# A change to a kernel

A Trainium2 kernel in raw Bass. Each change is traced through the code before it is run; then its result is given, and at the end why.

## The inputs

From the reference program:

~~~python
kernel_name = 'mk_sandwich_d1_jaxref_r2_0fa37c'
~~~

The reference program's inputs, by name, type and shape:

~~~text
L0_attn_x: float32 [1, 8192, 512]
L0_attn_in_proj_w: float32 [512, 1024]
L0_attn_in_proj_b: float32 [1024]
L0_attn_conv_w: float32 [512, 1, 3]
L0_attn_conv_b: float32 [512]
L0_attn_logit_a: float32 [512]
L0_attn_ssm_b: float32 [512]
L0_attn_ssm_c: float32 [512]
L0_attn_ssm_d: float32 [512]
L0_attn_out_proj_w: float32 [512, 512]
L0_attn_out_proj_b: float32 [512]
L0_attn_ln_w: float32 [512]
L0_attn_ln_b: float32 [512]
L0_ffn_W1: float32 [2048, 512]
L0_ffn_b1: float32 [2048]
L0_ffn_W2: float32 [512, 2048]
L0_ffn_b2: float32 [512]
~~~

## The kernel

This version passes the check below. Parts that the changes do not touch are left out, as marked.

~~~python
from contextlib import ExitStack
import concourse.bass as bass
from concourse import mybir
P = 128
D = 512
TT = 512
NB = TT // P
KC = D // P
LAG = 4
X_SLOTS = 4
G_SLOTS = 5
H_SLOTS = 6
# ... lines 13 to 23 left out
BIN, CW, CB, LA, SB, SC, SD, B1 = 0, 8, 20, 24, 28, 32, 36, 40
NPAR = 56
RAW_SLOTS = 4
# ... lines 27 to 43 left out
ORDER = ([(W1_CHUNK, i) for i in range(8)] + [(W2_CHUNK, i) for i in range(4)] + [(W1_CHUNK, i) for i in range(8, 12)]
         + [(W2_CHUNK, i) for i in range(4, 9)] + [(W1_CHUNK, i) for i in range(12, 16)]
         + [(W2_CHUNK, i) for i in range(9, 16)])
N_KEPT, N_RING = 16, 20
# ... lines 48 to 50 left out
def run(items):
    for _, work in sorted(items, key=lambda item: item[0]):
        work()
def spread(at, step, works):
    return [(at + step * i, w) for i, w in enumerate(works)]
def build(nc, x, w_in, w_out, w1t, w2t, params, rows, out):
    T = x.shape[0]
    NT = T // TT
    FF = w1t.shape[1]
# ... lines 60 to 66 left out
    w_out_d = w_out.rearrange("(k p) n -> p k n", p=P)
    w1_d = w1t.rearrange("(k p) (q n) -> q p k n", p=P, n=512)
# ... lines 69 to 72 left out
    with ExitStack() as ctx:
        def sb(name, shape, dt=F32):
            return ctx.enter_context(nc.sbuf_tensor(name, shape, dt))
        def sem(name):
            return ctx.enter_context(nc.semaphore(name))
# ... lines 78 to 86 left out
        par = sb("par", [P, NPAR])
        xs = sb("xs", [P, X_SLOTS, NB, D])
        xn = sb("xn", [P, D])
        tp = sb("tp", [P, T_SLOTS, 2, D], F16)
        hb = sb("hb", [P, NB, D])
# ... lines 92 to 96 left out
        yb = sb("yb", [P, KC, TT])
# ... lines 98 to 104 left out
        wo_raw = x3T[:, :, :].rearrange("p k t -> p (k t)").bitcast(F32).rearrange("p (k n) -> p k n", k=KC)
        w1_raw = [ring[:, 0:4, :], ring[:, 4:8, :], xs[:, X_SLOTS - 1], ring[:, 8:12, :]]
        w2_raw = [ring[:, 8:12, :], wo_raw]
# ... lines 108 to 112 left out
        rsc = sb("rsc", [P, 3, NB])
        c0 = sb("c0", [P, 4, NB])
# ... lines 115 to 119 left out
        ones = sb("ones", [P, P])
        wmax = sb("wmax", [P, 8])
        wrow = sb("wrow", [P, 4])
        sig = sb("sig", [P, 1])
        inv_sig = sb("inv_sig", [P, 1])
        bu_sig = sb("bu_sig", [P, KC])
# ... lines 126 to 131 left out
        thr = sb("thr", [P, 2])
        thr_s = sb("thr_s", [P, 2])
        misc = [ctx.enter_context(nc.psum_tensor(f"misc{i}", [P, 512], F32)) for i in range(2)]
        f1b = [ctx.enter_context(nc.psum_tensor(f"f1b{i}", [P, 512], F32)) for i in range(2)]
        f2b = [ctx.enter_context(nc.psum_tensor(f"f2b{i}", [P, 512], F32)) for i in range(NB)]
        x_in = [sem(f"x_in{i}") for i in range(X_SLOTS)]
        x0_in = [sem(f"x0_in{j}") for j in range(NB)]
        par_in, wout_in, row_in = sem("par_in"), sem("wout_in"), sem("row_in")
        win_in = [sem(f"win_in{k}") for k in range(KC)]
        w1_in = [sem(f"w1_in{q}") for q in range(4)]
        w2_in = [sem(f"w2_in{i}") for i in range(4)]
        ring_in = [sem(f"ring_in{i}") for i in range(RAW_SLOTS)]
        pair_in = [sem(f"pair_in{i}") for i in range(2)]
        out_st = [sem(f"out_st{i}") for i in range(NB)]
        const_ok, prep, pmx, pm1 = sem("const_ok"), sem("prep"), sem("pmx"), sem("pm1")
        win_h, win_l, wo_h, wo_l = sem("win_h"), sem("win_l"), sem("wo_h"), sem("wo_l")
        abs_ok = [sem("abs_ok_act"), sem("abs_ok_dve")]
        thr_ok, thr_mm, sign_ok, w_ok = sem("thr_ok"), sem("thr_mm"), sem("sign_ok"), sem("w_ok")
        par_ok, tanh_ok, b1_mm = sem("par_ok"), sem("tanh_ok"), sem("b1_mm")
        bn_ok = [sem(f"bn_ok{i}") for i in range(5)]
# ... lines 152 to 157 stand in the diff
        tap1, tap0, tap2, scan_ok, carry_ok, dv_ok, y_ok, sy_ok, u_mm, g_ok, ghi_ok, glo_ok = (
            sem("tap1"), sem("tap0"), sem("tap2"), sem("scan_ok"), sem("carry_ok"), sem("dv_ok"),
            sem("y_ok"), sem("sy_ok"), sem("u_mm"), sem("g_ok"), sem("ghi_ok"), sem("glo_ok"))
        res_ok, resb_ok, o_mm, h_ok, a1_ok, a2_ok, x1_ok, n3_ok, x3_hi, x3_lo = (
            sem("res_ok"), sem("resb_ok"), sem("o_mm"), sem("h_ok"), sem("a1_ok"), sem("a2_ok"),
            sem("x1_ok"), sem("n3_ok"), sem("x3_hi"), sem("x3_lo"))
        f2_sum, fin_last, xc_ok = sem("f2_sum"), sem("fin_last"), sem("xc_ok")
        f1_mm, gelu_ok, hh_ok, hl_ok, f2_mm, f_ok, fn_ok, fin_ok = (
            sem("f1_mm"), sem("gelu_ok"), sem("hh_ok"), sem("hl_ok"), sem("f2_mm"), sem("f_ok"),
# ... lines 167 to 173 stand in the diff
            groups += [("o", c, j) for j in range(NB)] if c is not None else []
            groups += [("v", n, b) for b in range(KC)] if n is not None else []
        misc_no = {g: i for i, g in enumerate(groups)}
        reader = {"u": g_ok, "v": v_ok, "o": h_ok}
# ... lines 178 to 182 left out
        block_no = {b: i for i, b in enumerate(blocks)}
        def wait_transposed(eng, m):
            eng.wait_ge(transposed[m % T_SLOTS], 16 * (m // T_SLOTS + 1))
        def wait_tile(eng, kind, t):
# ... lines 187 to 203 stand in the diff
            return bn[:, ln, :, :]
        def chunk_dst(o):
            kind, i = ORDER[o]
            return w1[:, i % KC, (i // KC) * 512:(i // KC + 1) * 512] if kind == W1_CHUNK else w2[:, i, :]
        def chunk_src(o):
            kind, i = ORDER[o]
            return w1_d[i // KC][:, i % KC, :] if kind == W1_CHUNK else w2_d[i // 4][:, i % 4, :]
        def chunk_raw(o):
            kind, i = ORDER[o]
# ... lines 213 to 226 left out
        def _(sp):
            def load_x(t):
                if t >= X_SLOTS:
                    sp.wait_ge(fin_ok, NB * (t - X_SLOTS + 1))
                if t == X_SLOTS - 2:
                    sp.wait_ge(win_l, 2 * KC)
# ... lines 233 to 241 stand in the diff
                    sp.wait_ge(abs_ok[0], 2 + i - 1)
                sp.dma_start(dst, w2_d[group]).then_inc(w2_in[i], 16)
            def reload(o):
                if o < N_RING:
                    sp.wait_ge(w_ok, o - RAW_SLOTS + 1)
                    done = ring_in[o % RAW_SLOTS]
                else:
                    if o == N_RING + 1:
                        sp.wait_ge(w_ok, place[W2_CHUNK, 3] + 1)
                    elif o > N_RING + 1:
                        sp.wait_ge(w_ok, o - 1)
                    done = pair_in[(o - N_RING) % 2]
# ... lines 254 to 260 left out
            def transpose(kind, t, j):
                if kind == "t1":
                    dst, split = x1T[:, t % 2], x1_lo
                    if t > 1 and j == 0:
                        sp.wait_ge(u_mm, KC * (t - 1))
                else:
                    dst, split = x3T_of(t), x3_lo
# ... lines 268 to 277 left out
            def transposes(kind, t):
                for j in range(NB):
                    transpose(kind, t, j)
            sp.dma_start(par[:, :], params).then_inc(par_in, 16)
            for j in range(NB):
                sp.dma_start(xs[:, 0, j, :], x_d[0, :, j, :]).then_inc(x0_in[j], 16)
            for k in range(KC):
# ... lines 285 to 300 stand in the diff
            load_x(3)
            reload(N_RING + 2)
            transposes("t1", 3)
# ... lines 304 to 318 left out
                store(NT - 1, j)
            for j in range(NB):
                sp.wait_ge(out_st[j], 16 * NT)
# ... lines 322 to 334 stand in the diff
                return bank(kind, t, i)
            def in_proj(kind, t, b, done):
# ... lines 337 to 343 stand in the diff
                c0_, s_ = (D if kind == "v" else 0) + b * P, t % 2
                for k in range(KC):
                    wh, wl = win_hi[:, k, c0_:c0_ + P], win_lo[:, k, c0_:c0_ + P]
                    if (kind, t, b) == ("v", 0, 0):
                        pe.wait_ge(win_l, k + 1)
                    pe.matmul(o[:, :], wh, x1T[:, s_, k, :], start=k == 0, stop=False)
                    pe.matmul(o[:, :], wh, x1T[:, s_, KC + k, :], start=False, stop=False)
                    mm = pe.matmul(o[:, :], wl, x1T[:, s_, k, :], start=False, stop=k == KC - 1)
                mm.then_inc(done, 1)
            def o(c, j):
                out_ = take("o", c, j)
                js = slice(j * P, (j + 1) * P)
                for k in range(KC):
                    pe.wait_ge(glo_ok, KC * c + k + 1)
                    pe.matmul(out_[:, :], g_hi[:, k, js], wo_hi[:, k, :], start=k == 0, stop=False)
                    pe.matmul(out_[:, :], g_hi[:, k, js], wo_lo[:, k, :], start=False, stop=False)
                    mm = pe.matmul(out_[:, :], g_lo[:, k, js], wo_hi[:, k, :], start=False, stop=k == KC - 1)
                mm.then_inc(o_mm, 1)
# ... lines 362 to 367 stand in the diff
                        js = slice(j * P, (j + 1) * P)
                        pe.matmul(outs[j][:, :], g_hi[:, k, js], wo_hi[:, k, :], start=k == 0, stop=False)
                        pe.matmul(outs[j][:, :], g_hi[:, k, js], wo_lo[:, k, :], start=False, stop=False)
                        mm = pe.matmul(outs[j][:, :], g_lo[:, k, js], wo_hi[:, k, :], start=False, stop=k == KC - 1)
                        if k == KC - 1:
                            mm.then_inc(o_mm, 1)
            def f1(t, j):
# ... lines 375 to 380 stand in the diff
                    pe.wait_ge(gelu_ok, i - 1)
                b, src = f1b[i % 2], x3T_of(t)
                for k in range(KC):
# ... lines 384 to 387 left out
            def f2_last():
                for q in range(NB):
                    for j in range(FC - LAG, FC):
# ... lines 391 to 393 left out
                        pe.matmul(f2b[q][:, :], h_hi[:, i % H_SLOTS, qs], w2[:, j, :], start=False, stop=False)
                        mm = pe.matmul(f2b[q][:, :], h_lo[:, i % H_SLOTS, qs], w2[:, j, :], start=False, stop=j == FC - 1)
                    mm.then_inc(f2_sum, 1)
            def f2(t, j):
# ... lines 398 to 403 stand in the diff
                for q in range(NB):
                    qs = slice(q * P, (q + 1) * P)
                    pe.matmul(f2b[q][:, :], h_hi[:, i % H_SLOTS, qs], w2[:, j, :], start=j == 0, stop=False)
                    mm = pe.matmul(f2b[q][:, :], h_lo[:, i % H_SLOTS, qs], w2[:, j, :], start=False, stop=j == FC - 1)
                mm.then_inc(f2_mm, 1)
            def warm(n):
                for _ in range(n):
# ... lines 411 to 449 stand in the diff
                    for j in range(half(s)):
                        f1(fa, j)
                        if j >= LAG:
# ... lines 453 to 459 stand in the diff
                if c is not None and s < NT:
                    for j in range(NB):
# ... lines 462 to 483 left out
        def _(ve_):
            chain = [0]
            def link(ins):
                ins.then_inc(prep, 1)
                chain[0] += 1
                ve_.wait_ge(prep, chain[0])
# ... lines 490 to 493 left out
            def aggr(ln, t, j):
                ve_.wait_ge(bn_ok[ln], NB * t + j + 1)
                if t > 0:
                    ve_.wait_ge(rs_ok[ln], t)
                ve_.bn_aggr(mean_var(ln)[:, j, :], raw_stats(ln)[:, j, :]).then_inc(mv_ok[ln], 1)
# ... lines 499 to 524 left out
            def x_stats(n, j):
                if n == 0:
                    ve_.wait_ge(x0_in[j], 16)
                elif j == 0:
                    ve_.wait_ge(x_in[n % X_SLOTS], 16 * (n // X_SLOTS + (1 if n % X_SLOTS else 0)))
                stats(0, n, j, xs[:, n % X_SLOTS, j, :])
            def ln1(n, at=0.0):
                def st(j):
                    x_stats(n, j)
                return (spread(at, .01, [lambda j=j: st(j) for j in range(NB)])
                        + spread(at + .04, .001, [lambda j=j: aggr(0, n, j) for j in range(NB)]))
            def taps(c, b, first):
                i = KC * c + b
                if first:
# ... lines 539 to 543 left out
                    src, w, done = v[:, c % 2, b, 0:TT], par[:, CW + b:CW + b + 1], tap0
                else:
# ... lines 546 to 550 left out
                    src, w, done = v[:, c % 2, b, 2:TT + 2], par[:, CW + 8 + b:CW + 9 + b], tap2
                dst = vl[:, b, :]
                ve_.scalar_tensor_tensor(out=dst, in0=src, scalar=w, in1=dst,
                                         op0=ALU.mult, op1=ALU.add).then_inc(done, 1)
            def scan(c, b):
                i = KC * c + b
                ve_.wait_ge(tap2, i + 1)
                ve_.wait_ge(dv_ok, i + 1)
                if c > 0:
                    ve_.wait_ge(carry_ok, i - KC + 1)
                ve_.tensor_tensor_scan(out=vl[:, b, :], data0=a_par[:, b:b + 1].to_broadcast([P, TT]),
                                       data1=vl[:, b, :],
                                       initial=carry[:, b:b + 1] if c > 0 else 0.0,
                                       op0=ALU.mult, op1=ALU.add).then_inc(scan_ok, 1)
            def y(c, b):
                i = KC * c + b
                ve_.wait_ge(scan_ok, i + 1)
                ve_.wait_ge(dv_ok, i + 1)
                dst = yb[:, b, :]
                ve_.scalar_tensor_tensor(out=dst, in0=vl[:, b, :], scalar=cb_par[:, b:b + 1], in1=dst,
                                         op0=ALU.mult, op1=ALU.add).then_inc(y_ok, 1)
# ... lines 572 to 578 left out
            def gate(c, b):
                i = KC * c + b
                ve_.wait_ge(sy_ok, i + 1)
                ve_.wait_ge(u_mm, i + 1)
                dst = yb[:, b, :]
                ve_.scalar_tensor_tensor(out=dst, in0=bank("u", c, b)[:, :], scalar=bu_sig[:, b:b + 1], in1=dst,
                                         op0=ALU.add, op1=ALU.mult).then_inc(g_ok, 1)
            def gate_lo(c, b):
                ve_.wait_ge(ghi_ok, KC * c + b + 1)
                ve_.tensor_tensor(g_lo[:, b, :], yb[:, b, :], g_hi[:, b, :].bitcast(F32),
                                  ALU.subtract).then_inc(glo_ok, 1)
            def t_lo(kind, t, j):
                src, ok, done = (xn_of(t, j), x1_hi, x1_lo) if kind == "t1" else (hb_of(t)[:, j, :], x3_hi, x3_lo)
                r = block_no[kind, t, j] % T_SLOTS
                ve_.wait_ge(ok, NB * t + j + 1)
                ve_.scalar_tensor_tensor(out=tp[:, r, 1, :], in0=src, scalar=ACT_SCALE, in1=tp[:, r, 0, :],
                                         op0=ALU.mult, op1=ALU.subtract).then_inc(done, 1)
            def h_add(c, j):
                ve_.wait_ge(o_mm, NB * c + j + 1)
                ve_.wait_ge(resb_ok, NB * c + j + 1)
                dst = hb_of(c)[:, j, :]
                ve_.scalar_tensor_tensor(out=dst, in0=bank("o", c, j)[:, :], scalar=inv_sig[:, 0:1],
                                         in1=dst, op0=ALU.mult, op1=ALU.add).then_inc(h_ok, 1)
            def h_stats(c, j):
                ve_.wait_ge(h_ok, NB * c + j + 1)
# ... lines 604 to 612 stand in the diff
                    ve_.wait_ge(a1_ok, NB * c + j + 1)
                    ve_.scalar_tensor_tensor(out=h[:, j, :], in0=h[:, j, :], scalar=rsc[:, 0, j:j + 1],
                                             in1=lnb_row, op0=ALU.mult, op1=ALU.add).then_inc(a2_ok, 1)
                def b_stats(j):
# ... lines 617 to 632 stand in the diff
                return spread(AT_NORMS if c < NT - 1 else AT_NORMS_LAST, .25, [lambda f=f, j=j: f(j) for f in kinds for j in range(NB)])
            def less_shift(j):
                t = NT - 1
                xsj = xs[:, t % X_SLOTS, j, :]
                ve_.wait_ge(rs_ok[2], NT)
                ve_.tensor_scalar(xsj, xsj, c0[:, t % 4, j:j + 1], None, ALU.subtract).then_inc(xc_ok, 1)
            def setup_in_proj():
                for k in range(KC):
# ... lines 641 to 667 stand in the diff
                ve_.scalar_tensor_tensor(out=win_lo[:, k, hs:hs + D], in0=wf[:, k, hs:hs + D],
                                         scalar=wmax[:, 7:8], in1=win_hi[:, k, hs:hs + D],
                                         op0=ALU.mult, op1=ALU.subtract).then_inc(win_l, 1)
            def setup_params():
                ve_.wait_ge(par_in, 16)
                ve_.tensor_tensor(cb_par[:, :], par[:, SC:SC + KC], par[:, SB:SB + KC], ALU.mult).then_inc(par_ok, 1)
                ve_.wait_ge(tanh_ok, 1)
                ve_.tensor_scalar(a_par[:, :], a_par[:, :], 1.0, 0.5, ALU.add, ALU.mult).then_inc(par_ok, 1)
                ve_.tensor_reduce(b1_sum[:, :], par[:, B1:B1 + FC], AX.X, ALU.add,
                                  apply_absolute_value=True).then_inc(par_ok, 1)
            def ffn_scale():
# ... lines 679 to 686 left out
                ve_.reciprocal(f_sc[:, :], f_inv[:, :]).then_inc(par_ok, 1)
            def setup_out_proj(k):
                ve_.wait_ge(wo_h, k + 1)
                ve_.tensor_tensor(wo_lo[:, k, :], wo_raw[:, k, :], wo_hi[:, k, :].bitcast(F32),
                                  ALU.subtract).then_inc(wo_l, 1)
            def threshold_sum(m):
                ve_.wait_ge(abs_ok[0], 2 if m == 0 else 6)
                ve_.wait_ge(abs_ok[1], 2)
# ... lines 695 to 701 stand in the diff
                ve_.wait_ge(w1_in[q], 16)
                ve_.tensor_reduce(asum[:, q:q + 1], w1_raw[q].rearrange("p k n -> p (k n)"), AX.X, ALU.add,
                                  apply_absolute_value=True).then_inc(abs_ok[1], 1)
            def ternary(o):
                m = 0 if ORDER[o][0] == W1_CHUNK else 1
                wait_chunk(ve_, o)
                ve_.wait_ge(sign_ok, signs(o))
                ve_.scalar_tensor_tensor(out=chunk_dst(o), in0=chunk_raw(o), scalar=thr[:, m:m + 1],
                                         in1=chunk_dst(o), op0=ALU.is_gt, op1=ALU.min,
                                         saturate=False).then_inc(w_ok, 1)
# ... lines 712 to 786 stand in the diff
                items = []
                if e is not None and e != NT - 3:
# ... lines 789 to 880 left out
        def _(act):
# ... lines 882 to 905 left out
            def centre_tap(c, b):
                i = KC * c + b
                act.wait_ge(v_ok, i + 1)
                if c > 0:
                    act.wait_ge(y_ok, i - KC + 1)
                    act.wait_ge(carry_ok, i - KC + 1)
                act.activation(vl[:, b, :], v[:, c % 2, b, 1:TT + 1], ACT.Identity,
                               bias=par[:, CB + b:CB + b + 1], scale=par[:, CW + 4 + b:CW + 5 + b]).then_inc(tap1, 1)
            def d_conv(c, b):
                i = KC * c + b
# ... lines 916 to 923 stand in the diff
                if c == NT - 1:
                    act.wait_ge(fin_ok, NB * (NT - X_SLOTS + 1))
                else:
                    act.wait_ge(x3_lo, NB * (c - 1) + j + 1)
# ... lines 928 to 931 left out
            def silu_y(c, b):
                act.wait_ge(y_ok, KC * c + b + 1)
                act.activation(yb[:, b, :], yb[:, b, :], ACT.Silu).then_inc(sy_ok, 1)
            def gate_hi(c, b):
                act.wait_ge(g_ok, KC * c + b + 1)
                if b == 0 and c > 0:
                    act.wait_ge(o_mm, NB * c)
                act.activation(g_hi[:, b, :], yb[:, b, :], ACT.Copy).then_inc(ghi_ok, 1)
            def norm_x(n, j):
# ... lines 941 to 947 stand in the diff
            def t_hi(kind, t, j):
                src, ok, done = (xn_of(t, j), xn_ok, x1_hi) if kind == "t1" else (hb_of(t)[:, j, :], n3_ok, x3_hi)
                m = block_no[kind, t, j]
# ... lines 951 to 953 left out
                act.activation(tp[:, m % T_SLOTS, 0, :], src, ACT.Copy, scale=ACT_SCALE).then_inc(done, 1)
            def front(n, j):
                norm_x(n, j)
                t_hi("t1", n, j)
            def silu_v(n, b):
                act.wait_ge(v_mm, KC * n + b + 1)
                if n > 1 and b == 0:
                    act.wait_ge(tap2, KC * (n - 1))
                if n > 0 and b == 0:
                    act.wait_ge(left_ok, n)
                    if n > 1:
                        act.wait_ge(right_ok, n - 1)
                act.activation(v[:, n % 2, b, 1:TT + 1], bank("v", n, b)[:, :], ACT.Silu,
                               bias=par[:, BIN + KC + b:BIN + KC + b + 1], scale=inv_sig[:, 0:1]).then_inc(v_ok, 1)
            def abs_sum(n, i, src, loaded):
                act.wait_ge(loaded, 16)
                if n >= 4:
                    act.wait_ge(abs_ok[0], n - 3)
                act.activation(w2[:, 4 * (n % 4):4 * (n % 4) + 4, :].rearrange("p c n -> p (c n)"), src.rearrange("p c n -> p (c n)"), ACT.Abs,
                               accum_out=asum[:, i:i + 1], saturate=False).then_inc(abs_ok[0], 1)
# ... lines 974 to 977 left out
            def sign_w1(q):
                sign_block(w1[:, :, q * 512:(q + 1) * 512], w1_raw[q], w1_in[q], 0)
# ... lines 980 to 984 left out
            def split_in(i):
                k, hs = i % KC, (D if i < KC else 0)
                act.wait_ge(prep, 2)
                act.activation(win_hi[:, k, hs:hs + D], wf[:, k, hs:hs + D], ACT.Copy,
                               scale=wmax[:, 7:8]).then_inc(win_h, 1)
            def split_out(k):
                act.wait_ge(wout_in, 16)
# ... lines 992 to 1050 stand in the diff
                fa, c, n, e = tiles(s)
                items = []
                if e is not None:
# ... lines 1054 to 1106 left out
            for i, (j0, j1) in enumerate(FINAL):
                act.wait_ge(rs_ok[4], NT + i)
# ... lines 1109 to 1111 left out
        def _(pool):
            chain = [0]
            def link(ins):
# ... lines 1115 to 1126 stand in the diff
                if n > 4:
                    pool.wait_ge(res_ok, NB * (n - 4))
                rstd(0, n, rs1[:, n % 4, :], False)
                link(pool.tensor_tensor(tmp4[:, 0, :], mean_var(0)[:, :, 0], rs1[:, n % 4, :], ALU.mult))
                pool.tensor_scalar(nm1[:, n % 4, :], tmp4[:, 0, :], -1.0, None, ALU.mult).then_inc(rs_ok[0], 1)
# ... lines 1132 to 1137 stand in the diff
                rstd(4, e, rs4[:, :], False)
                link(pool.tensor_tensor(tmp4[:, 1, :], mean_var(4)[:, :, 0], rs4[:, :], ALU.mult))
                link(pool.tensor_tensor(tmp4[:, 2, :], tmp4[:, 1, :], c0[:, e % 4, :], ALU.add))
                pool.tensor_scalar(nm4[:, :], tmp4[:, 2, :], -1.0, None, ALU.mult).then_inc(rs_ok[4], 1)
# ... lines 1142 to 1149 left out
            def keep_state(c, b):
                i = KC * c + b
                pool.wait_ge(scan_ok, i + 1)
                pool.tensor_copy(carry[:, b:b + 1], vl[:, b, TT - 1:TT]).then_inc(carry_ok, 1)
            def add_bias(c, j):
# ... lines 1155 to 1158 left out
                dst = hb_of(c)[:, j, :]
# ... lines 1160 to 1174 left out
            pool.memset(ones[:, :], 1.0).then_inc(const_ok, 1)
# ... lines 1176 to 1179 left out
            pool.memset(v[:, 0, :, 0:1], 0.0).then_inc(left_ok, 1)
            rstd_x(0)
            rstd_x(1)
# ... lines 1183 to 1200 stand in the diff
                items = []
                if s == NT - 1:
                    edges(NT)
# ... lines 1204 to 1255 left out
~~~

## The check

Each version is built for the chip and then run in the instruction-level simulator with its race detector on. The run must end, and the outputs must be finite and agree with the reference within bounds. A version can fail by a data race, a semaphore race, a deadlock, NaN or inf, wrong values, a read of memory that it has not written, or a refusal by the build. The simulator fills memory that was never written with NaN and refuses most reads of bytes that still belong to an earlier tile. The race detector takes semaphore waits and drains, with what follows from them, as order. Queue order serves between TensorE's matmuls and transposes, except in the row-tile case below; on another engine it does not order a compute instruction's write after an earlier compute instruction's read, whatever the distance. It also counts as data races, when nothing orders them, two engines on one PSUM bank and 32-partition quadrant, reads included; two matmuls from different row tiles of one tiling mode into one bank and quadrant; and two Pool instructions in which different Q7 cores both read or both write the same 16 partitions, the cores being counted from each operand's start partition. A wait on an engine's compute instruction covers its earlier compute instructions. Most reads of SBUF or PSUM bytes last written under another tensor's name are refused, padding included.

## Change 1, to the kernel above

~~~diff
--- before.py
+++ after.py
@@ -152,6 +152,7 @@
         mv_ok = [sem(f"mv_ok{i}") for i in range(5)]
         ve_ok, pool_ok = sem("ve_ok"), sem("pool_ok")
         rs_ok = [sem(f"rs_ok{i}") for i in range(5)]
+        half_ok = [sem(f"half_ok{i}") for i in range(4)]
         xn_ok, x1_hi, x1_lo, v_mm, v_ok = sem("xn_ok"), sem("x1_hi"), sem("x1_lo"), sem("v_mm"), sem("v_ok")
         transposed = [sem(f"transposed{i}") for i in range(T_SLOTS)]
         left_ok, right_ok, edge_ok = sem("left_ok"), sem("right_ok"), sem("edge_ok")
@@ -167,7 +168,7 @@
             sem("fn_ok"), sem("fin_ok"))
         def tiles(s):
             return [t if 0 <= t < NT else None for t in (s - 2, s - 1, s + 1, s - 3)]
-        groups = [("v", 2, b) for b in range(KC)]
+        groups = []
         for s in STEPS:
             _, c, n, _ = tiles(s)
             groups += [("u", c, b) for b in range(KC)] if c is not None else []
@@ -187,17 +188,21 @@
             for j in range(NB - T_SLOTS, NB):
                 wait_transposed(eng, block_no[kind, t, j])
         def bank(kind, t, i):
-            if (kind, t) in (("v", 0), ("u", 0)):
+            if (kind, t) == ("v", 0):
                 return f2b[i]
             if (kind, t) in (("v", 1), ("o", 0)):
-                return (misc + f1b)[i]
+                return (f1b + f2b[:2])[i]
+            if (kind, t) in (("u", 0), ("v", 2)):
+                return (misc + f2b[2:])[i]
             return misc[misc_no[kind, t, i] % 2]
+        def thr_bank(m):
+            return (f1b[0], f2b[KC - 1])[m][:, 0:1]
         def x3T_of(t):
             return x1T[:, t % 2] if t == NT - 2 else x3T
         def hb_of(c):
             return xs[:, NT % X_SLOTS] if c == NT - 1 else hb
         def xn_of(t, j):
-            return (hb, yb)[t][:, j, :] if t < 2 else xn[:, :]
+            return (hb, yb, yb)[t][:, j, :] if t < 3 else xn[:, :]
         def mean_var(ln):
             return mv[:, ln, :, :]
         def raw_stats(ln):
@@ -233,9 +238,13 @@
                 if t == X_SLOTS - 1:
                     sp.wait_ge(w_ok, N_RING)
                 sp.dma_start(xs[:, t % X_SLOTS, :, :], x_d[t]).then_inc(x_in[t % X_SLOTS], 16)
+            def load_w1(q):
+                if q == 2:
+                    sp.wait_ge(win_l, 2 * KC)
+                sp.dma_start(w1_raw[q], w1_d[q]).then_inc(w1_in[q], 16)
             def load_w2(i, group, dst):
                 if i == 0:
-                    sp.wait_ge(abs_ok[1], 1)
+                    sp.wait_ge(abs_ok[0], 1)
                 elif i == 1:
                     sp.wait_ge(wo_l, KC)
                 else:
@@ -285,16 +294,19 @@
                 sp.dma_start(wf[:, k, :], w_in_d[:, k, :]).then_inc(win_in[k], 16)
             load_x(1)
             transposes("t1", 0)
+            sp.dma_start(wo_raw, w_out_d).then_inc(wout_in, 16)
             sp.dma_start(row[:, :, :], rows.partition_broadcast(P)).then_inc(row_in, 16)
-            sp.dma_start(wo_raw, w_out_d).then_inc(wout_in, 16)
+            load_w1(0)
+            load_x(2)
+            load_w1(1)
             transposes("t1", 1)
-            load_x(2)
-            sp.dma_start(w1_raw[2], w1_d[2]).then_inc(w1_in[2], 16)
+            load_w1(3)
+            load_w1(2)
             load_w2(0, 1, w2_raw[0])
             load_w2(1, 2, w2_raw[1])
+            transposes("t1", 2)
             load_w2(2, 0, w2_raw[0])
             load_w2(3, 3, w2_raw[1])
-            transposes("t1", 2)
             transposes("t3", 0)
             for o in range(N_KEPT, N_RING + 2):
                 reload(o)
@@ -322,13 +334,19 @@
         @block.tensor
         def _(pe):
             def take(kind, t, i):
-                if (kind, t) in (("u", 0), ("o", 0)):
-                    pe.wait_ge(v_ok, i + 1 + (KC if kind == "o" else 0))
-                if t == 0 or (kind, t) == ("v", 1):
+                if (kind, t) == ("v", 1) and i >= 2:
+                    pe.wait_ge(v_ok, i - 1)
+                elif (kind, t) == ("u", 0) and i >= 2:
+                    pe.wait_ge(v_ok, i + 1)
+                elif (kind, t) == ("o", 0):
+                    pe.wait_ge(v_ok, KC + i + 1)
+                elif (kind, t) == ("v", 2):
+                    pe.wait_ge(g_ok, i + 1)
+                if t == 0 or (kind, t) in (("v", 1), ("v", 2)):
                     return bank(kind, t, i)
                 m = misc_no[kind, t, i]
                 if m < 2:
-                    pe.wait_ge(h_ok, m + 1)
+                    pe.wait_ge(v_ok, 2 * KC + m + 1)
                 else:
                     k, t0, i0 = groups[m - 2]
                     pe.wait_ge(reader[k], 4 * t0 + i0 + 1)
@@ -337,7 +355,7 @@
                 if b == 0:
                     wait_tile(pe, "t1", t)
                 o = take(kind, t, b)
-                if (kind, t, b) == ("v", 1, 2):
+                if (kind, t, b) == ("v", 1, 0):
                     pe.wait_ge(par_ok, 4)
                 if (kind, t, b) == ("u", 0, 0):
                     pe.wait_ge(win_l, 2 * KC)
@@ -362,6 +380,7 @@
             def o_first():
                 outs = [take("o", 0, j) for j in range(NB)]
                 pe.wait_ge(wo_l, KC)
+                pe.wait_ge(thr_ok, 2)
                 for k in range(KC):
                     pe.wait_ge(glo_ok, k + 1)
                     for j in range(NB):
@@ -375,6 +394,8 @@
                 i = FC * t + j
                 if t == 0:
                     pe.wait_ge(w_ok, place[W1_CHUNK, KC * (j // BQ) + KC - 1] + 1)
+                if i < 2:
+                    pe.wait_ge(h_ok, i + 1)
                 if j == 0:
                     wait_tile(pe, "t3", t)
                 if i >= 2:
@@ -398,6 +419,10 @@
                 i = FC * t + j
                 if j == 0 and t > 0:
                     pe.wait_ge(f_ok, NB * t)
+                elif j == 0:
+                    pe.wait_ge(h_ok, NB)
+                    pe.wait_ge(v_ok, 3 * KC)
+                    pe.wait_ge(thr_ok, 4)
                 pe.wait_ge(hl_ok, i + 1)
                 if t == 0:
                     pe.wait_ge(w_ok, place[W2_CHUNK, j] + 1)
@@ -411,39 +436,43 @@
                     pe.matmul(f1b[1][:, 0:P], ones[:, :], ones[:, :], start=True, stop=True)
             def setup_in_proj():
                 pe.wait_ge(x1_hi, 2)
-                warm(8)
+                warm(6)
                 pe.wait_ge(pmx, KC + 1)
                 pe.transpose(f2b[0][0:1, 0:P], wmax[:, 5:6], ident[:, :]).then_inc(pm1, 1)
                 warm(4)
                 pe.wait_ge(pmx, KC + 2)
                 pe.matmul(f2b[1][:, 0:1], ones[0:1, :], wrow[0:1, 0:1], start=True, stop=True).then_inc(pm1, 1)
                 warm(4)
+                pe.wait_ge(x1_lo, 3)
+                warm(16)
             def threshold(m):
-                if m == 0:
-                    pe.wait_ge(v_ok, KC)
-                else:
-                    pe.wait_ge(g_ok, KC)
+                pe.wait_ge(v_ok, KC + 1 if m == 0 else 3 * KC)
                 pe.wait_ge(thr_ok, 2 * m + 1)
-                pe.matmul(f2b[KC - 1][:, m:m + 1], ones[:, :], thr_s[:, m:m + 1], start=True, stop=True).then_inc(thr_mm, 1)
+                pe.matmul(thr_bank(m), ones[:, :], thr_s[:, m:m + 1], start=True, stop=True).then_inc(thr_mm, 1)
             def ffn_scale():
                 pe.wait_ge(par_ok, 3)
                 pe.matmul(f1b[0][:, 0:1], ones[:, :], b1_sum[:, :], start=True, stop=True).then_inc(b1_mm, 1)
             pe.wait_ge(const_ok, 3)
             ffn_scale()
             setup_in_proj()
-            for t in range(2):
-                for b in range(KC):
-                    in_proj("v", t, b, v_mm)
+            for b in range(KC):
+                in_proj("v", 0, b, v_mm)
+            in_proj("u", 0, 0, u_mm)
+            in_proj("u", 0, 1, u_mm)
+            for b in range(KC):
+                in_proj("v", 1, b, v_mm)
+            in_proj("u", 0, 2, u_mm)
             threshold(0)
-            for b in range(KC):
-                if b == KC - 1:
-                    pe.wait_ge(thr_ok, 2)
-                in_proj("u", 0, b, u_mm)
+            in_proj("u", 0, 3, u_mm)
             o_first()
             for b in range(KC):
-                if b == 2:
-                    threshold(1)
                 in_proj("v", 2, b, v_mm)
+            in_proj("u", 1, 0, u_mm)
+            in_proj("u", 1, 1, u_mm)
+            threshold(1)
+            pe.wait_ge(x3_lo, 3)
+            pe.wait_ge(h_ok, 2)
+            warm(24)
             for s in STEPS:
                 fa, c, n, _ = tiles(s)
                 if fa is not None:
@@ -453,7 +482,7 @@
                             f2(fa, j - LAG)
                 left = [lambda j=j: f2(fa, j) for j in range(half(s) - LAG, half(s))] if fa is not None and s < NT else []
                 if c is not None and s < NT:
-                    for b in range(KC):
+                    for b in range(2 if c == 1 else 0, KC):
                         in_proj("u", c, b, u_mm)
                 for f in left:
                     f()
@@ -604,9 +633,13 @@
                 stats(1, c, j, hb_of(c)[:, j, :])
             def norms(c):
                 h, xsl = hb_of(c), xs[:, c % X_SLOTS]
+                def wait_rstd(ln, j):
+                    if c == 0 and j == 0:
+                        ve_.wait_ge(half_ok[ln], 1)
+                    elif j == (2 if c == 0 else 0):
+                        ve_.wait_ge(rs_ok[ln], c + 1)
                 def a1(j):
-                    if j == 0:
-                        ve_.wait_ge(rs_ok[1], c + 1)
+                    wait_rstd(1, j)
                     ve_.scalar_tensor_tensor(out=h[:, j, :], in0=h[:, j, :], scalar=mean_var(1)[:, j, 0:1],
                                              in1=lnw_row, op0=ALU.subtract, op1=ALU.mult).then_inc(a1_ok, 1)
                 def a2(j):
@@ -617,16 +650,14 @@
                     ve_.wait_ge(a2_ok, NB * c + j + 1)
                     stats(2, c, j, h[:, j, :])
                 def x1(j):
-                    if j == 0:
-                        ve_.wait_ge(rs_ok[2], c + 1)
+                    wait_rstd(2, j)
                     ve_.scalar_tensor_tensor(out=xsl[:, j, :], in0=h[:, j, :], scalar=rsc[:, 1, j:j + 1],
                                              in1=xsl[:, j, :], op0=ALU.mult, op1=ALU.add).then_inc(x1_ok, 1)
                 def c_stats(j):
                     ve_.wait_ge(x1_ok, NB * c + j + 1)
                     stats(3, c, j, xsl[:, j, :])
                 def n3(j):
-                    if j == 0:
-                        ve_.wait_ge(rs_ok[3], c + 1)
+                    wait_rstd(3, j)
                     ve_.tensor_scalar(h[:, j, :], xsl[:, j, :], mean_var(3)[:, j, 0:1], rsc[:, 2, j:j + 1],
                                       ALU.subtract, ALU.mult).then_inc(n3_ok, 1)
                 kinds = [a1, a2, b_stats, lambda j: aggr(2, c, j), x1, c_stats, lambda j: aggr(3, c, j), n3]
@@ -641,27 +672,23 @@
                     ve_.wait_ge(win_in[k], 16)
                     ve_.tensor_reduce(wmax[:, k:k + 1], wf[:, k, :], AX.X, ALU.max,
                                       apply_absolute_value=True).then_inc(pmx, 1)
-                    if k:
-                        t_lo("t1", 0, k - 1)
                 ve_.wait_ge(pmx, KC)
                 link(ve_.tensor_reduce(wmax[:, 4:5], wmax[:, 0:KC], AX.X, ALU.max))
                 ve_.tensor_scalar(wmax[:, 5:6].bitcast(U32), wmax[:, 4:5].bitcast(U32), 0x7F800000, None,
                                   ALU.bitwise_and).then_inc(pmx, 1)
-                t_lo("t1", 0, NB - 1)
+                t_lo("t1", 0, 0)
                 ve_.wait_ge(pm1, 1)
                 ve_.tensor_reduce(wrow[0:1, 0:1], f2b[0][0:1, 0:P], AX.X, ALU.max).then_inc(pmx, 1)
-                x_stats(1, 0)
+                t_lo("t1", 0, 1)
                 ve_.wait_ge(pm1, 2)
                 ve_.tensor_scalar(wmax[:, 6:7], f2b[1][:, 0:1], 2.0 ** -100, 2.0 ** -13,
                                   ALU.max, ALU.mult).then_inc(pmx, 1)
                 ve_.wait_ge(pmx, KC + 3)
                 link(ve_.reciprocal(wmax[:, 7:8], wmax[:, 6:7]))
-                for j in range(1, NB):
-                    x_stats(1, j)
-                for j in range(NB):
-                    aggr(0, 1, j)
+            def setup_scales():
                 link(ve_.tensor_scalar(inv_sig[:, :], wmax[:, 6:7], 1.0 / ACT_SCALE, None, ALU.mult))
                 link(ve_.tensor_scalar(sig[:, :], wmax[:, 7:8], ACT_SCALE, None, ALU.mult))
+                ve_.tensor_scalar(bu_sig[:, :], par[:, BIN:BIN + KC], sig[:, 0:1], None, ALU.mult).then_inc(par_ok, 1)
             def setup_split(i):
                 k, hs = i % KC, (D if i < KC else 0)
                 ve_.wait_ge(win_h, i + 1)
@@ -695,7 +722,7 @@
                 ve_.tensor_reduce(thr_s[:, m:m + 1], asum[:, 4 * m:4 * m + 4], AX.X, ALU.add).then_inc(thr_ok, 1)
             def threshold(m):
                 ve_.wait_ge(thr_mm, m + 1)
-                link(ve_.tensor_scalar(thr[:, m:m + 1], f2b[KC - 1][:, m:m + 1], 1.0 / (D * FF), 1e-8, ALU.mult, ALU.max))
+                link(ve_.tensor_scalar(thr[:, m:m + 1], thr_bank(m), 1.0 / (D * FF), 1e-8, ALU.mult, ALU.max))
                 ve_.tensor_scalar(thr[:, m:m + 1], thr[:, m:m + 1], 0.5, None, ALU.mult).then_inc(thr_ok, 1)
                 ve_.wait_ge(thr_ok, 2 * m + 2)
             def abs_sum(q):
@@ -712,75 +739,83 @@
             run(ln1(0))
             setup_params()
             setup_in_proj()
+            t_lo("t1", 0, 2)
+            t_lo("t1", 0, 3)
             for k in range(KC):
                 setup_split(k)
+                x_stats(1, k)
+            for j in range(NB):
+                aggr(0, 1, j)
             ffn_scale()
-            for j in range(NB):
-                t_lo("t1", 1, j)
             for k in range(KC):
                 setup_split(KC + k)
-            abs_sum(3)
-            ve_.tensor_scalar(bu_sig[:, :], par[:, BIN:BIN + KC], sig[:, 0:1], None, ALU.mult).then_inc(par_ok, 1)
-            for b in range(KC):
-                taps(0, b, True)
+            setup_scales()
+            setup_out_proj(0)
+            t_lo("t1", 1, 0)
+            setup_out_proj(1)
+            t_lo("t1", 1, 1)
+            setup_out_proj(2)
+            t_lo("t1", 1, 2)
+            setup_out_proj(3)
+            t_lo("t1", 1, 3)
+            run(ln1(2))
+            abs_sum(0)
+            taps(0, 0, True)
+            taps(0, 1, True)
+            abs_sum(1)
+            taps(0, 2, True)
+            taps(0, 3, True)
+            taps(0, 0, False)
+            scan(0, 0)
+            y(0, 0)
+            taps(0, 1, False)
+            threshold_sum(0)
+            scan(0, 1)
+            taps(0, 2, False)
+            y(0, 1)
             ve_.wait_ge(par_ok, 8)
-            taps(0, 0, False)
-            setup_out_proj(0)
-            setup_out_proj(1)
-            taps(0, 1, False)
-            scan(0, 0)
-            abs_sum(2)
-            threshold_sum(0)
-            setup_out_proj(2)
-            setup_out_proj(3)
-            y(0, 0)
-            taps(0, 2, False)
-            scan(0, 1)
-            y(0, 1)
-            threshold(0)
+            gate(0, 0)
+            scan(0, 2)
             taps(0, 3, False)
-            scan(0, 2)
             y(0, 2)
-            gate(0, 0)
-            scan(0, 3)
-            y(0, 3)
             gate_lo(0, 0)
             gate(0, 1)
+            scan(0, 3)
+            threshold(0)
+            y(0, 3)
+            gate_lo(0, 1)
             gate(0, 2)
-            gate_lo(0, 1)
+            gate_lo(0, 2)
+            t_lo("t1", 2, 0)
             gate(0, 3)
-            gate_lo(0, 2)
             gate_lo(0, 3)
-            for o in range(4):
-                ternary(o)
-            for j in range(NB):
-                h_add(0, j)
-                h_stats(0, j)
-            for j in range(NB):
-                aggr(1, 0, j)
-            run(ln1(2))
+            for j in range(1, NB):
+                t_lo("t1", 2, j)
             first = norms(0)
-            run(first[:2 * NB])
-            t_lo("t1", 2, 0)
-            run(first[2 * NB:2 * NB + 2])
-            t_lo("t1", 2, 1)
-            run(first[2 * NB + 2:4 * NB])
-            ternary(4)
-            t_lo("t1", 2, 2)
-            ternary(5)
-            run(first[4 * NB:5 * NB])
-            t_lo("t1", 2, 3)
-            run(first[5 * NB:7 * NB])
-            ternary(6)
-            ternary(7)
+            A1, A2, B_STATS, B_AGGR, X1, C_STATS, C_AGGR, N3 = range(8)
+            def first_norm(kind, js):
+                for j in js:
+                    first[NB * kind + j][1]()
+            pairs = range(0, 2), range(2, 4)
+            for js in pairs:
+                for j in js:
+                    h_add(0, j)
+                    h_stats(0, j)
+                for j in js:
+                    aggr(1, 0, j)
+            for js in pairs:
+                for kind in (A1, A2, B_STATS, B_AGGR):
+                    first_norm(kind, js)
             threshold_sum(1)
-            for j in range(NB):
-                run(first[7 * NB + j:7 * NB + j + 1])
-                if j:
-                    t_lo("t3", 0, j - 1)
-            t_lo("t3", 0, NB - 1)
+            for js in pairs:
+                for kind in (X1, C_STATS, C_AGGR):
+                    first_norm(kind, js)
             threshold(1)
-            for o in range(8, 12):
+            for js in pairs:
+                first_norm(N3, js)
+                for j in js:
+                    t_lo("t3", 0, j)
+            for o in range(12):
                 ternary(o)
             for s in STEPS:
                 fa, c, n, e = tiles(s)
@@ -916,8 +951,8 @@
                 act.wait_ge(tap2, i + 1)
                 if c > 0:
                     act.wait_ge(glo_ok, i - KC + 1)
-                elif b == 0:
-                    act.wait_ge(x1_lo, 2 * NB)
+                if c < 2 and b == 0:
+                    act.wait_ge(x1_lo, NB * (c + 2))
                 act.activation(yb[:, b, :], vl[:, b, :], ACT.Copy,
                                scale=par[:, SD + b:SD + b + 1]).then_inc(dv_ok, 1)
             def residual(c, j):
@@ -941,7 +976,9 @@
                 i = NB * n + j
                 if j == 0:
                     act.wait_ge(rs_ok[0], n + 1)
-                if i > 2 * NB:
+                if n == 2:
+                    act.wait_ge(glo_ok, j + 1)
+                elif i > 3 * NB:
                     act.wait_ge(x1_lo, i)
                 act.activation(xn_of(n, j), xs[:, n % X_SLOTS, j, :], ACT.Identity, bias=nm1[:, n % 4, j:j + 1],
                                scale=rs1[:, n % 4, j:j + 1]).then_inc(xn_ok, 1)
@@ -992,59 +1029,50 @@
                 act.activation(wo_hi[:, k, :], wo_raw[:, k, :], ACT.Copy).then_inc(wo_h, 1)
             act.wait_ge(par_in, 16)
             act.activation(a_par[:, :], par[:, LA:LA + KC], ACT.Tanh, scale=0.5).then_inc(tanh_ok, 1)
-            act.wait_ge(win_in[2], 16)
-            for q in (0, 1, 3):
-                act.dma_start(w1_raw[q], w1_d[q]).then_inc(w1_in[q], 16)
             for j in range(NB):
                 front(0, j)
-            abs_sum(0, 0, w1_raw[0], w1_in[0])
+            for i in range(2 * KC):
+                split_in(i)
             for k in range(KC):
-                split_in(k)
+                split_out(k)
             for j in range(NB):
                 front(1, j)
-            for k in range(KC):
-                split_in(KC + k)
             for b in range(KC):
                 silu_v(0, b)
+                centre_tap(0, b)
+            abs_sum(0, 3, w1_raw[3], w1_in[3])
             silu_v(1, 0)
-            for b in range(KC):
-                centre_tap(0, b)
-            split_out(0)
-            split_out(1)
+            d_conv(0, 0)
             silu_v(1, 1)
-            d_conv(0, 0)
-            split_out(2)
-            split_out(3)
+            abs_sum(1, 2, w1_raw[2], w1_in[2])
+            silu_y(0, 0)
             silu_v(1, 2)
             d_conv(0, 1)
-            abs_sum(1, 1, w1_raw[1], w1_in[1])
-            silu_y(0, 0)
             silu_v(1, 3)
             d_conv(0, 2)
             silu_y(0, 1)
             gate_hi(0, 0)
             d_conv(0, 3)
             silu_y(0, 2)
-            sign_w1(0)
             gate_hi(0, 1)
             silu_y(0, 3)
             gate_hi(0, 2)
+            front(2, 0)
             gate_hi(0, 3)
-            sign_w1(1)
+            for j in range(1, NB):
+                front(2, j)
+            abs_sum(2, 4, w2_raw[0], w2_in[0])
+            abs_sum(3, 5, w2_raw[1], w2_in[1])
             for b in range(KC):
                 centre_tap(1, b)
-            abs_sum(2, 4, w2_raw[0], w2_in[0])
-            abs_sum(3, 5, w2_raw[1], w2_in[1])
-            front(2, 0)
-            front(2, 1)
             abs_sum(4, 6, w2_raw[0], w2_in[2])
-            front(2, 2)
             abs_sum(5, 7, w2_raw[1], w2_in[3])
-            front(2, 3)
+            sign_w1(0)
+            for b in range(KC):
+                silu_v(2, b)
+            sign_w1(1)
             for j in range(NB):
                 t_hi("t3", 0, j)
-            for b in range(KC):
-                silu_v(2, b)
             act.wait_ge(abs_ok[0], 6)
             sign_block(w2[:, 0:4, :], w2_raw[0], w2_in[2], 1)
             for s in STEPS:
@@ -1115,12 +1143,12 @@
                 ins.then_inc(pool_ok, 1)
                 chain[0] += 1
                 pool.wait_ge(pool_ok, chain[0])
-            def rstd(ln, t, dst, last, js=slice(0, NB)):
+            def rstd(ln, t, dst, last, js=slice(0, NB), done=None):
                 pool.wait_ge(mv_ok[ln], NB * t + js.stop)
                 link(pool.tensor_scalar(ve[:, ln, js], mean_var(ln)[:, js, 1], EPS, None, ALU.add))
                 ins = pool.tensor_tensor(dst, ve[:, ln, js], mhalf[:, js], ALU.pow)
                 if last:
-                    ins.then_inc(rs_ok[ln], 1)
+                    ins.then_inc(done or rs_ok[ln], 1)
                 else:
                     link(ins)
             def rstd_x(n):
@@ -1132,6 +1160,9 @@
             def rstd_b(c):
                 rstd(2, c, rsc[:, 1, :], False)
                 pool.tensor_tensor(c0[:, c % 4, :], mean_var(2)[:, :, 0], rsc[:, 1, :], ALU.mult).then_inc(rs_ok[2], 1)
+            def rstd_b_half(js, done):
+                rstd(2, 0, rsc[:, 1, js], False, js)
+                pool.tensor_tensor(c0[:, 0, js], mean_var(2)[:, js, 0], rsc[:, 1, js], ALU.mult).then_inc(done, 1)
             def rstd_f(e):
                 if e > 0:
                     pool.wait_ge(fn_ok, NB * e)
@@ -1183,18 +1214,23 @@
             pool.wait_ge(row_in, 16)
             for j in range(NB):
                 add_bias(0, j)
+            rstd_x(2)
             first_edge(0)
             first_edge(1)
+            keep_state(0, 0)
             first_edge(2)
-            keep_state(0, 0)
+            keep_state(0, 1)
             first_edge(3)
             pool.tensor_copy(v[:, 1, :, 0:1], v[:, 0, :, TT:TT + 1]).then_inc(left_ok, 1)
-            for b in range(1, KC):
-                keep_state(0, b)
-            rstd(1, 0, rsc[:, 0, :], True)
-            rstd_x(2)
-            rstd_b(0)
-            rstd(3, 0, rsc[:, 2, :], True)
+            keep_state(0, 2)
+            keep_state(0, 3)
+            halves = slice(0, 2), slice(2, NB)
+            for i, js in enumerate(halves):
+                rstd(1, 0, rsc[:, 0, js], True, js, (half_ok[1], rs_ok[1])[i])
+            for i, js in enumerate(halves):
+                rstd_b_half(js, (half_ok[2], rs_ok[2])[i])
+            for i, js in enumerate(halves):
+                rstd(3, 0, rsc[:, 2, js], True, js, (half_ok[3], rs_ok[3])[i])
             edges(2)
             for s in STEPS:
                 fa, c, n, e = tiles(s)
~~~

### Trace

1. Hunks in order.
   - Semaphores: adds `half_ok[0..3]`.
   - Banks: `groups` starts empty. v0 takes f2b0-3. v1 and o0 take f1b0, f1b1, f2b0, f2b1. u0 and v2 take misc0, misc1, f2b2, f2b3. The thresholds take column 0 of f1b0 and f2b3. `xn_of(2)` is yb.
   - SP: ACT's raw loads of w1 groups 0, 1 and 3 move here, and the raw weight loads are reordered.
   - PE: new waits in `take`, `o_first`, `f1` and `f2`; u0/v1 interleaved; u(1,0) and u(1,1) hoisted; longer `warm` runs.
   - DVE: new setup order, with `inv_sig`, `sig` and `bu_sig` in `setup_scales`; the first norms run in halves; twelve ternaries last.
   - ACT: `d_conv` and `norm_x` waits, new order.
   - Pool: half rstds, `rstd_x(2)` earlier, `keep_state` interleaved.

2. f1b0 in order: the b1 matmul, v(1,0), thr0, o(0,0), f1.
   - v(1,0) waits `par_ok` 4; the exact read of the b1 sum is in left-out lines. `setup_params` gives 3, and the old bank user used the same count.
   - thr0 waits `v_ok` 5 (silu_v(1,0)) and `thr_ok` 1.
   - o(0,0) waits `v_ok` 5, and `pe.wait_ge(thr_ok, 2)` follows the DVE read of thr0.
   - f1 with i=0 waits `h_ok` 1, the read by `h_add(0,0)`.

   f1b1: the warm runs are TensorE only. v(1,1) follows, o(0,1) waits `v_ok` 6, and `warm(24)` waits `h_ok` 2. All reads are enclosed.

3. f2b.
   - The scale transpose in f2b0 is read before `pmx` 6. The f2b1 scalar is read before the splits that v(0,0) awaits.
   - v(1,2) and v(1,3) wait `v_ok` 1 and 2. u(0,2) and u(0,3) wait `v_ok` 3 and 4.
   - o(0,2) and o(0,3) wait `v_ok` 7 and 8. v(2,2) and v(2,3) wait `g_ok` 3 and 4.
   - thr1 in f2b3 waits `v_ok` 12.
   - The first f2 waits `h_ok` 4, `v_ok` 12 and `thr_ok` 4, which covers all four banks.

   The Trainium skill's PSUM page makes any two engines on one bank and quadrant collide, reads included. Each handover above has a semaphore.

4. misc. u(0,0) and u(0,1) are first users. v(2,0) and v(2,1) wait `g_ok` 1 and 2. u(1,0) has m=0 if `STEPS` begins with c=1; it waits `2 * KC + m + 1` = 9, silu_v(2,0), and m=1 waits 10. For m=2 the reader of `groups[0]` is `g_ok` 5. Four entries were dropped, so parity is unchanged. The loop's `range(2 if c == 1 else 0, KC)` avoids a double count of `u_mm`.

5. Raw weights.
   - `load_x(2)` and `load_w1(2)` (xs[3]) wait `win_l` 8, after the last split that reads `wf`.
   - `load_w2(0)` overwrites ring[8:12], which holds w1 group 3. `abs_sum(0, 3, ...)` is now the first `abs_ok[0]` increment, so the wait for 1 is the right reader.
   - `load_w2(1)` waits `wo_l` 4. i=2 and i=3 wait `abs_ok[0]` 3 and 4, the readers of groups 1 and 2.
   - asum columns 0 and 1 come from DVE and 2 and 3 from ACT, so `threshold_sum(0)`'s counts of 2 and 2 fit.

6. Can `silu_v(0,0)` read `inv_sig` too early? The write moved behind all eight splits, while v(0,0) waits only `win_l` 4, so `v_mm` 1 alone does not cover it. ACT first runs `front(1, 0..3)`, whose `t_hi` takes tp slots for blocks 4 to 7. With fewer than four slots, block 7 reuses the slot of block 4 or later; that slot's transpose needs `t_lo("t1", 1, 0)`, which DVE issues after the linked `setup_scales`. `T_SLOTS` and lines 951-953 are left out. `range(NB - T_SLOTS, NB)` bounds it by 4 and reads as a smaller number. With four slots the order would be missing. The printed lines do not prove a fault, but this stays the weakest spot.

7. `bu_sig`: DVE gates wait `par_ok` 8, and it is still the last of those increments. `sig` is linked before it.

8. yb. `front(2,j)` writes yb[j] after `glo_ok` j+1, which follows `gate_hi` through `ghi_ok`. `d_conv(0,0)` waits `x1_lo` 8 and `d_conv(1,0)` 12, after the last `t_lo` of tiles 1 and 2. Tile 3 is first in xn: i=12 needs no wait, and i=13 waits 13.

9. Setup deadlock check.
   - ACT blocks at `d_conv(0,0)` on `tap2` 1; DVE needs the edge from v(1,0), already done.
   - `threshold_sum(0)` needs `abs_sum(1,2)`, which ACT runs after silu_v(1,1). v(1,1) needs no later DVE work.
   - Pool's `keep_state(0,0)` wants scan 1, issued before DVE needs edge 2. `keep_state(0,1)` wants scan 2, issued before edge 3 is needed.
   - `gate_lo(0,1)` needs `gate_hi(0,1)`, after silu_y(0,2), after y(0,2): done.
   - `t_lo("t1", 2, 0)` needs `front(2,0)`: `rs_ok[0]` 3 from the earlier `rstd_x(2)`, fed by `ln1(2)`; `glo_ok` 1 is met.
   - `gate_lo(0,3)` needs `gate_hi(0,3)`, right after `front(2,0)`. No cycle.

10. Second threshold. DVE waits `thr_mm` 2; PE waits `v_ok` 12; ACT reaches silu_v(2,3) after the abs sums and sign 0. v2 needs `g_ok` 4 and transposes of tile 2, which SP issues before `load_w2(2)`. silu_v(2) needs `tap2` 4 and `left_ok` 2 from printed Pool lines; the increment of `right_ok` is unseen. Pool's halves need only aggregates that DVE issues before `threshold(1)`. PE's later `x3_lo` 3 wait comes after its thr1 matmul, so DVE can reach those `t_lo`.

11. Halves. First half: columns 0:2, `mv_ok` 2, `half_ok[ln]` 1. Second: 2:4, `mv_ok` 4, `rs_ok[ln]` 1. DVE waits at j=0 and j=2 accordingly. For c≥1, j=0 waits `rs_ok` c+1, so one count per tile is kept. Index `NB * kind + j` matches the list built kind by kind. Dividing `ve`, `rsc` and `c0` by columns is legal Pool SBUF work.

12. Ternaries 0 to 11 run after both thresholds, in the same `w_ok` order; PE, SP reloads and ACT signs use counts only. The same order makes `place` valid. ACT's sign of w2[0:4] waits `abs_ok[0]` 6, after the scratch writes there.

13. Forecast: a pass is likeliest. The riskiest access is ACT's early read of `inv_sig`, closed by the tp slot reuse ahead of `t_lo("t1", 1, ...)` if there are fewer than four slots. Otherwise the failure would be a race there.

Verdict before the run: it passes the check (chance of passing: 70 in 100).

### Result

The version failed with a data race.

~~~text
RaceCondition: Single-core race (core 0)
READ(inv_sig) without proper synchronization with prior op WRITE(inv_sig) which is DVE instruction #45, but this READ is only synchronized with DVE instructions through #36.
Prior Instruction I-8312 : DVE TensorScalarPtr out=[dt.float32@inv_sig_set:[[1, 128], [1, 1]]] in=[dt.float32@wmax_set+6:[[8, 128], [1, 1]], 0.00048828125] op0=AluOpType.mult reverse0=False op1=AluOpType.bypass reverse1=False apply_transpose=False is_tensor_scalar_addr=False is_scalar_tensor_tensor=False is_tensor_tensor_scan=False negate_second_output=False  update:S[prep]++1
Current Instruction I-12826 : ACT Activation wait:S[v_mm]>=1 out=[dt.float32@vb_set+1:[[4112, 128], [1, 512]]] in=[dt.float32@f2b0_set:[[512, 128], [1, 512]], dt.float32@par_set+4:[[56, 128], [1, 1]], dt.float32@inv_sig_set:[[1, 128], [1, 1]], 0] func=ActivationFunctionType.Silu  update:S[v_ok]++1
~~~

## Trying a fix

Step 6 found this spot: ACT `silu_v(0, 0)` waits `v_mm` 1, which covers DVE only through #36, while #45 writes `inv_sig`. `par_ok` 8, from `bu_sig` behind the linked `inv_sig`, supplies the order. Moving `setup_scales` forward would disturb the `par_ok` 4 that v(1,0) awaits.

~~~diff
--- before.py
+++ after.py
@@ -994,4 +994,6 @@
                 t_hi("t1", n, j)
             def silu_v(n, b):
+                if n == 0 and b == 0:
+                    act.wait_ge(par_ok, 8)
                 act.wait_ge(v_mm, KC * n + b + 1)
                 if n > 1 and b == 0:
~~~

The new wait follows `bu_sig`, which DVE issues only after `link` has waited for the `inv_sig` write, so every `silu_v` is ordered. DVE reaches `setup_scales` with the help of splits that ACT has already issued, so no cycle forms. The count 8 is the one the DVE gates use, though some increments are left out. A later race that this one hid is the main remaining risk. Chance of passing: 80 in 100.

The patched version passed the check.

The passing run, in the simulator and not on a chip, bears out that the read of `inv_sig` lacked an order, which the wait cures. `par_ok` 8 also waits for `sig` and `bu_sig`, which is more than this read needs. The cause says "covers DVE only through #36" of `v_mm` 1; the message says it of the whole read. Moving the `inv_sig` line alone ahead of the splits would leave the `par_ok` counts unchanged.

## Why change 1 failed

Before the change, `inv_sig` was written inside `setup_in_proj`, ahead of every `setup_split`. PE's `pe.wait_ge(win_l, k + 1)` for the first `v` group therefore carried that write to ACT, since a wait on a DVE instruction covers its earlier ones. Moved behind the splits, the write lost that cover.

The Trainium skill's architecture page says engines synchronise only through semaphores, so a chip could scale `v` by a stale value.

The trace in hindsight. Step 6 found the exact pair, "`v_mm` 1 alone does not cover it", and then let it go. It relied on tp slot reuse with fewer than four slots, from `range(NB - T_SLOTS, NB)`, which "reads as a smaller number". That expression allows four just as well, and `T_SLOTS` is not printed. The reported coverage shows that no such reuse ordered the read.

The printed lines already showed that neither `silu_v` nor `in_proj("v", 0, ...)` gained a wait when the write moved. With no printed line restoring the order, the verdict should have been a race.

Step 13 repeats the error by resting its forecast on the same conditional closure.

Step 7 holds for `bu_sig`, whose gates wait `par_ok` 8, and the patched version uses that same count for ACT. The run of the patched version showed no second fault.

To carry over. When a producer moves later on its engine, recount for each cross-engine reader which of that engine's instructions its waits still cover. An ordering that depends on an unprinted slot count is not shown to close the gap.
